# A change to a kernel

A Trainium2 kernel in raw Bass. Each change is traced through the code before it is run; then its result is given, and at the end why.

## The inputs

The reference program's inputs, by name, type and shape:

~~~text
x: float32 [4, 128, 128]
ctx_1024: float32 [4, 2048, 128]
mask_BxSxS2_bk1: bool [4, 128, 2048]
L0_xattn_Wq: float32 [128, 128]
L0_xattn_bq: float32 [128]
L0_xattn_Wk: float32 [128, 128]
L0_xattn_bk: float32 [128]
L0_xattn_Wv: float32 [128, 128]
L0_xattn_bv: float32 [128]
L0_xattn_Wo: float32 [128, 128]
L0_xattn_bo: float32 [128]
L0_attn_rms_w: float32 [128]
L0_attn_in_proj_w: float32 [128, 800]
L0_attn_in_proj_b: float32 [800]
L0_attn_conv_w: float32 [256, 4]
L0_attn_conv_b: float32 [256]
L0_attn_gate_w: float32 [256, 112]
L0_attn_gate_b: float32 [112]
L0_attn_log_dt_scale: float32 [16]
L0_attn_Q_w: float32 [256, 256]
L0_attn_readout_w: float32 [32, 256]
L0_attn_out_w: float32 [256, 128]
L0_attn_gn_w: float32 [256]
L0_attn_gn_b: float32 [256]
L0_attn_D_param: float32 [256]
L0_ffn_kernel: float32 [128, 128]
L0_ffn_bias: float32 [128]
L0_ffn_a: float32 [128, 16]
L0_ffn_b: float32 [16, 128]
~~~

## The kernel

This version passes the check below. Parts that the changes do not touch are left out, as marked.

~~~python
from contextlib import ExitStack
import concourse.bass as bass
from concourse import mybir
ALU = mybir.AluOpType
ACT = mybir.ActivationFunctionType
F32 = mybir.dt.float32
BF16 = mybir.dt.bfloat16
U8 = mybir.dt.uint8
U16 = mybir.dt.uint16
I32 = mybir.dt.int32
AX = mybir.AxisListType
P = 128
NB = 4
S = 128
DM = 128
NK = 2048
H = 16
DH = DM // H
BLK = 512
KT = BLK // P
TOK = NB * S
DI = 256
HD = DI // H
C = 4
NC = S // C
NPAIR = C * (C - 1) // 2
BIG = 1.0e30
SCALE = float(DH) ** -0.5
EPS_LN = 1e-5
EPS_RMS = 1e-6
GN = 16
LN2 = 0.6931471805599453
ONES_PAIR = 1.0 + 0x3F80 / 2.0 ** 23
NBLK = NK // BLK
UNITS = 2 * KT
ALL_MASKED = NB * (NK - BLK) // 2 * 0x0101
K_LEVEL = [0, 1, 2, 0, 1, 0]
Q_LEVEL = [0, 0, 0, 1, 1, 2]
NTERM = len(K_LEVEL)
MROW = NTERM * DH
VEC = {n: i for i, n in enumerate(
    ["bq", "bk", "rms", "xg_b0", "xg_b1", "k_b0", "k_b1", "z_b0", "z_b1", "v_b"]
    + [f"cw{i}{j}" for i in range(2) for j in range(4)]
    + ["cb0", "cb1", "gn_w0", "gn_w1", "gn_b0", "gn_b1", "d0", "d1", "gate_b", "log_dt", "freq", "sgn",
       "eps_ln", "eps_both", "root_shift", "norm_floor", "norm_eps", "one"])}
NVEC = len(VEC)
def perceiver_kernel(nc, x, ctx_t, mask, wq, wk, wv, wo, vec, rows, ident, avg, heads, w_in, w_gate, w_q, w_read,
                     w_out, ffn_w, ffn_at, ffn_b, out):
    ctx = ExitStack()
    with ctx:
        def sb(name, shape, dt=F32):
            return ctx.enter_context(nc.sbuf_tensor(name, shape, dt))
        def pb(name, shape, dt=F32):
            return ctx.enter_context(nc.psum_tensor(name, shape, dt))
        def sem(name):
            return ctx.enter_context(nc.semaphore(name))
        scratch = nc.dram_tensor("scratch", [2 * DI + 2 * H + 9 * H, TOK], F32, kind="Internal").ap()
        ROW_K, ROW_Q, ROW_V, ROW_G = 0, DI, 2 * DI, 2 * DI + 2 * H
        ROW_N = ROW_G + 7 * H
# ... lines 60 to 70 left out
        heads_sb = sb("heads_sb", [P, 2, H])
# ... lines 72 to 83 left out
        mv = sb("mv", [P, NB, 2])
        lnv = sb("lnv", [P, NB])
        rstd = sb("rstd", [P, NB])
        xn = sb("xn", [P, NB, DM])
        xn_t = sb("xn_t", [P, TOK])
        xb = sb("xb", [P, NB, DM])
        q_f = sb("q_f", [P, TOK])
# ... lines 91 to 112 left out
        def chain_view(stack, half):
            flat = stack[:, :, :].rearrange("p h k -> p (h k)").bitcast(F32)
            return flat[:, 2048 * half:2048 * (half + 1)]
# ... lines 116 to 123 left out
        SLOT = C + 1
        NS = (NC + 1) * SLOT
        bank = flat2[:, 0:(HD + 1) * NS].rearrange("p (d n) -> p d n", d=HD + 1)
        bank_c = bank.rearrange("p d (c j) -> p d c j", j=SLOT)
        at = [(HD + 1) * NS]
        def carve(n):
            at[0] += n
            return flat2[:, at[0] - n:at[0]]
# ... lines 132 to 139 left out
        squares = chain_view(k_stack[3], 0).rearrange("p (i t) -> p i t", i=4)
# ... lines 141 to 145 left out
        rq2 = sb("rq2", [P, NB])
# ... lines 147 to 163 left out
        knorm_rows = k_r[0:H, :]
        qnorm_rows = q_split[:, :, :].rearrange("p l t -> p (l t)").bitcast(F32)[0:H, 0:TOK]
        g_rows = q_r[0:7 * H, :]
        v_own, v_swap = v_flat[:, 0:S], v_flat[:, S:2 * S]
        sig_bc, sig_br = pair(v_flat, 1), pair(v_flat, 2)
# ... lines 169 to 175 left out
        T = dict(zip(names, room))
        ab, ee, uu, lnu, corr, sp = (pair(v_flat, 3 + i) for i in range(6))
# ... lines 178 to 185 left out
        gdm = sb("gdm", [P, 8])
        gdv = sb("gdv", [P, 8])
        gln = sb("gln", [P, 8])
        grs = sb("grs", [P, 8])
        gsc = sb("gsc", [P, 8])
        gbi = sb("gbi", [P, 8])
        yn = sigc
# ... lines 193 to 212 left out
        SA = [pb(f"SA{i}", [P, BLK]) for i in range(2)]
        SB = [pb(f"SB{i}", [P, 2, BLK]) for i in range(2)]
        MI = pb("MI", [P, BLK])
        OT = pb("OT", [P, BLK])
# ... lines 217 to 230 left out
        ln_var = sem("ln_var")
# ... lines 232 to 263 left out
        act_done = sem("act_done")
# ... lines 265 to 269 left out
        kp_copied = sem("kp_copied")
        vp_done = sem("vp_done")
        vp_copied = sem("vp_copied")
# ... lines 273 to 295 left out
        c1_done = sem("c1_done")
# ... lines 297 to 301 left out
        gv_done = sem("gv_done")
        grs_done = sem("grs_done")
# ... lines 304 to 319 left out
        mm_g = sem("mm_g")
# ... lines 321 to 332 left out
        g_maskset = sem("g_maskset")
        g_q = sem("g_q")
        bank_set = sem("bank_set")
        norm_copied = sem("norm_copied")
        norm_stored = sem("norm_stored")
        norm_loaded = sem("norm_loaded")
        squared = sem("squared")
        pool_done = sem("pool_done")
        phasors_done = sem("phasors_done")
        prefix_done = sem("prefix_done")
        fades_done = sem("fades_done")
        rq_done = sem("rq_done")
        rk_done = sem("rk_done")
        turn_done = sem("turn_done")
        chunks_done = sem("chunks_done")
        pool_retrieved = sem("pool_retrieved")
        norms_summed = sem("norms_summed")
# ... lines 350 to 354 left out
        dve_post = sem("dve_post")
        def col(name, n=P):
            return vec_sb[0:n, VEC[name]:VEC[name] + 1]
# ... lines 358 to 361 left out
        DVE_CHUNKS = 4
        POOL_CHUNKS = [(0, 8), (8, 8), (16, 8), (24, NC - DVE_CHUNKS - 24)]
# ... lines 364 to 381 left out
        def _(sp):
# ... lines 383 to 435 left out
            for s in range(2):
                sp.dma_start(v_own[64 * s:64 * (s + 1), :], v_src[s]).then_inc(v_loaded, 16)
                sp.dma_start(v_swap[64 * s:64 * (s + 1), :], v_src[1 - s]).then_inc(v_loaded, 16)
            sp.wait_ge(gate_copied, 1)
            sp.dma_start(scratch[ROW_G:ROW_G + 7 * H, :], g_rows).then_inc(g_stored, 16)
            sp.wait_ge(g_stored, 16)
            for s in range(2):
                sp.dma_start(g_ch[64 * s:64 * (s + 1), :, :],
                             scratch[ROW_G:ROW_G + 7 * H, :].rearrange("(h g) (b t) -> b h g t", g=7, b=NB))\
                    .then_inc(g_loaded, 16)
            for rows_of, row, copied, store, load, dst in (
                    (knorm_rows, ROW_N, norm_copied, norm_stored, norm_loaded, T["nk"]),
                    (qnorm_rows, ROW_N + H, norm_copied, norm_stored, norm_loaded, T["nq"])):
                nth = 1 if dst is T["nk"] else 2
                sp.wait_ge(copied, nth)
                sp.dma_start(scratch[row:row + H, :], rows_of).then_inc(store, 16)
                sp.wait_ge(store, 16 * nth)
                for s in range(2):
                    sp.dma_start(dst[64 * s:64 * (s + 1), :],
                                 scratch[row:row + H, :].rearrange("h (b t) -> b h t", b=NB)).then_inc(load, 16)
            sp.wait_ge(qp_copied, 2)
            sp.dma_start(scratch[ROW_Q:ROW_Q + DI, :].rearrange("(i p) t -> p i t", i=2), kq_rows[:, 2:4, :])\
                .then_inc(q_stored, 16)
            sp.wait_ge(q_stored, 16)
            for s in range(2):
                sp.dma_start(q_ch[64 * s:64 * (s + 1), :],
                             scratch[ROW_Q:ROW_Q + DI, :].rearrange("(h d) (b t) -> b h d t", d=HD, b=NB))\
                    .then_inc(q_loaded, 16)
            sp.wait_ge(res_done, 1)
            sp.dma_start(out.rearrange("b s d -> s b d"), res[:, :, :]).then_inc(stored, 16)
            sp.wait_ge(stored, 16)
        @block.gpsimd
        def _(pool):
# ... lines 469 to 490 left out
            G = nc.gpsimd
# ... lines 492 to 508 left out
            def run(ins):
                pool_n[0] += 1
                ins.then_inc(pool_done, 1)
            def settle():
                pool.wait_ge(pool_done, pool_n[0])
            def twist(re, im, dst, src, by, p0, p1):
                run(G.tensor_tensor(p0, src, by[0], ALU.mult))
                run(G.tensor_tensor(p1, src, by[1], ALU.mult))
                settle()
                run(G.tensor_tensor(re(dst), re(p0), im(p1), ALU.subtract))
                run(G.tensor_tensor(im(dst), im(p0), re(p1), ALU.add))
# ... lines 520 to 523 left out
            for r, off in enumerate((1, 2)):
                X, Y = inside[r % 2], inside[1 - r % 2]
# ... lines 526 to 535 left out
            while off < NC:
                X, Y = tot[r % 2], tot[1 - r % 2]
# ... lines 538 to 553 left out
                G.tensor_tensor(bank_c[:, 0:HD, 0:NC, 1 + j], kc[:, :, :, j],
                                fade_to_end.rearrange("p c o -> p o c").to_broadcast([P, HD, NC]), ALU.mult)\
                    .then_inc(bank_set, 1)
            pool.wait_ge(rq_done, 1)
            run(G.tensor_tensor(T["gq"][:, :], T["rq"][:, :], sig_bc[:, 1, :], ALU.mult))
            settle()
            G.tensor_tensor(T["t5"][:, :], T["gq"][:, :], ph[1][:, 0, :], ALU.mult).then_inc(turn_done, 1)
            G.tensor_tensor(T["t6"][:, :], T["gq"][:, :], ph[1][:, 1, :], ALU.mult).then_inc(turn_done, 1)
# ... lines 562 to 570 left out
        def _(act):
# ... lines 572 to 579 left out
            def k_evac(b):
                act.wait_ge(k_done, b + 1)
                src = SB[b // 2][:, b % 2, :]
                nc.scalar.activation(k_f[:, b, :], src, ACT.Identity, bias=col("bk")).then_inc(k_copied, 1)
                nc.scalar.activation(k_split[:, b, 0, :], src, ACT.Identity, bias=col("bk")).then_inc(k_copied, 1)
# ... lines 585 to 600 left out
            def v_evac(b):
                act.wait_ge(v_done, b + 1)
                nc.scalar.activation(v_ones[:, b, :, :, 0:DH],
                                     SB[b // 2][:, b % 2, :].rearrange("p (t h d) -> p t h d", t=KT, h=H), ACT.Copy)\
                    .then_inc(v_copied, 1)
# ... lines 606 to 608 left out
            def m_evac(b):
                act.wait_ge(mT_done, b + 1)
                nc.scalar.activation(m_t[:, b, :], MI[0:3 * H, 0:S // 2].bitcast(BF16), ACT.Copy).then_inc(mT_copied, 1)
            def m_stack(b):
                act.wait_ge(mT_copied, b + 1)
                act.dma_start(q_stack[MROW:MROW + 3, :, S * b:S * (b + 1)], m_t[:, b, :]).then_inc(m_stacked, 16)
# ... lines 615 to 664 left out
            def root_recip(dst, tmp, src, eps, ready, value, done, scale=1.0):
                act.wait_ge(ready, value)
                n = act_n[0] = act_n[0] + 1
                nc.scalar.activation(tmp, src, ACT.Ln, bias=eps, scale=scale).then_inc(act_done, 1)
                act.wait_ge(act_done, n)
                nc.scalar.activation(dst, tmp, ACT.Exp, scale=-0.5).then_inc(done, 1)
# ... lines 671 to 683 left out
            act.wait_ge(vp_done, 1)
            nc.scalar.activation(v_rows, SA[0][0:2 * H, :], ACT.Identity, bias=col("v_b", 2 * H)).then_inc(vp_copied, 1)
            for i in range(2):
                act.wait_ge(conv_done, i + 1)
                nc.scalar.activation(sigc[:, i, :], conv[:, i, :], ACT.Sigmoid).then_inc(sigc_done, 1)
            for i in range(2):
                act.wait_ge(z_done, i + 1)
                nc.scalar.activation(sigz[:, i, :], (SA[1], OT)[i][:, :], ACT.Sigmoid, bias=col(f"z_b{i}"))\
                    .then_inc(sigz_done, 1)
            act.wait_ge(gate_done, 1)
            nc.scalar.activation(g_rows, MI[0:7 * H, :], ACT.Identity, bias=col("gate_b", 7 * H)).then_inc(gate_copied, 1)
            for i in range(2):
                act.wait_ge(qp_done, i + 1)
                nc.scalar.activation(kq_rows[:, 2 + i, :], SB[0][:, i, :], ACT.Copy).then_inc(qp_copied, 1)
            for i, src in enumerate((SB[1][0:H, 0, :], SA[0][0:H, :])):
                act.wait_ge(norms_summed, i + 1)
                nc.scalar.activation((knorm_rows, qnorm_rows)[i], src, ACT.Copy).then_inc(norm_copied, 1)
            act.wait_ge(g_loaded, 32)
            nc.scalar.activation(sig_om[:, :], g_ch[:, 1, :], ACT.Sigmoid, scale=2.0).then_inc(sig_g, 1)
            nc.scalar.activation(sig_bc[:, :, :], g_ch[:, 2:4, :], ACT.Sigmoid).then_inc(sig_g, 1)
            nc.scalar.activation(sig_br[:, :, :], g_ch[:, 5:7, :], ACT.Sigmoid).then_inc(sig_g, 1)
            act.preload_act_table_set("natural_log_exp_and_others")
            nc.scalar.activation(ab[:, :, :], g_ch[:, 0:5:4, :], ACT.Abs).then_inc(abs_done, 1)
            act.wait_ge(abs_done, 1)
            nc.scalar.activation(ee[:, :, :], ab[:, :, :], ACT.Exp, scale=-1.0).then_inc(exp_g, 1)
            nc.scalar.activation(elds[:, :], col("log_dt"), ACT.Exp).then_inc(exp_g, 1)
            act.wait_ge(u_done, 1)
            nc.scalar.activation(lnu[:, :, :], uu[:, :, :], ACT.Ln).then_inc(ln_g, 1)
            def norm_recip(dst, tmp, src):
                nc.scalar.activation(tmp, src, ACT.Ln, scale=2.0 ** 30, bias=col("norm_floor")).then_inc(act_done, 1)
                for func, kw in ((ACT.Exp, dict(scale=0.5, bias=col("root_shift"))), (ACT.Ln, dict(bias=col("norm_eps")))):
                    act_n[0] += 1
                    act.wait_ge(act_done, act_n[0])
                    nc.scalar.activation(tmp, tmp, func, **kw).then_inc(act_done, 1)
                act_n[0] += 1
                act.wait_ge(act_done, act_n[0])
                return nc.scalar.activation(dst, tmp, ACT.Exp, scale=-1.0)
            act.wait_ge(ratio_done, 1)
            nc.scalar.activation(T["lr"][:, :], T["ratio"][:, :], ACT.Ln).then_inc(ln_g, 1)
            act.wait_ge(nsq_done, 1)
            n = act_n[0] = act_n[0] + 1
            nc.scalar.activation(T["lnsq"][:, :], T["nsq"][:, :], ACT.Ln).then_inc(act_done, 1)
            act.wait_ge(act_done, n)
            nc.scalar.activation(T["yy"][:, :], T["lnsq"][:, :], ACT.Exp, scale=-0.5).then_inc(mm_g, 1)
            act.wait_ge(ell_done, 1)
            nc.scalar.activation(T["mm"][:, :], T["ell"][:, :], ACT.Exp).then_inc(mm_g, 1)
            nc.scalar.activation(T["m2"][:, :], T["ell"][:, :], ACT.Exp, scale=2.0).then_inc(mm_g, 1)
            act.wait_ge(norm_loaded, 64)
            norm_recip(T["rk"][:, :], T["lnk"][:, :], T["nk"][:, :]).then_inc(rk_done, 1)
            act.wait_ge(c1_done, 1)
            n = act_n[0] = act_n[0] + 1
            nc.scalar.activation(T["l1"][:, :], T["c1"][:, :], ACT.Ln).then_inc(act_done, 1)
            act.wait_ge(act_done, n)
            nc.scalar.activation(T["rt"][:, :], T["l1"][:, :], ACT.Exp, scale=0.5).then_inc(mm_g, 1)
            act.wait_ge(norm_loaded, 64)
            norm_recip(T["rq"][:, :], T["lnq"][:, :], T["nq"][:, :]).then_inc(rq_done, 1)
            root_recip(grs[:, :], gln[:, :], MI[:, 8:16], col("eps_ln"), gv_done, 1, grs_done)
            for i in range(2):
                act.wait_ge(gbi_done, i + 1)
                for b in range(NB):
                    j = NB * i + b
                    nc.scalar.activation(yn[:, i, S * b:S * (b + 1)], SB[0][:, i, S * b:S * (b + 1)], ACT.Identity,
                                         scale=gsc[:, j:j + 1], bias=gbi[:, j:j + 1]).then_inc(yn_done, 1)
            root_recip(rstd[:, :], lnv[:, :], mv[:, :, 1], col("eps_ln"), ln_var, 3, ln_rstd)
            act.wait_ge(xnT_done, 3)
            nc.scalar.activation(xn_t[:, :], MI[:, :], ACT.Copy).then_inc(xnT_copied, 1)
        @block.vector
        def _(dve):
            count = [0]
            dve_done = dve_early
            def step(ins):
                count[0] += 1
                ins.then_inc(dve_done, 1)
            def link(ins):
                step(ins)
                dve.wait_ge(dve_done, count[0])
            nc.vector.memset(OT[:, :], 0.0).then_inc(ot_zeroed, 1)
            k0_filler = k_stack[0][:, :, :].rearrange("p h k -> p (h k)").bitcast(F32)
            nc.vector.memset(k0_filler[:, 0:1024], ONES_PAIR).then_inc(kst0_filled, 1)
            dve.wait_ge(s_x, 16)
            for b in range(NB):
                step(nc.vector.bn_stats(stats[:, b, :], x_sb[:, b, :]))
            dve.wait_ge(dve_done, count[0])
            for b in range(NB):
                last = nc.vector.bn_aggr(mv[:, b, :], stats[:, b, :])
                if b < NB - 1:
                    step(last)
            last.then_inc(ln_var, 1)
            dve.wait_ge(dve_done, count[0])
            nc.vector.memset(k0_filler[:, 1024:2048], ONES_PAIR).then_inc(kst0_filled, 1)
            dve.wait_ge(ln_rstd, 1)
            for b in range(NB):
                nc.vector.tensor_scalar(xn[:, b, :], x_sb[:, b, :], mv[:, b, 0:1], rstd[:, b:b + 1],
                                        ALU.subtract, ALU.mult).then_inc(xn_ready, 1)
            nc.vector.memset(k0_filler[:, 2048:4096], ONES_PAIR).then_inc(kst0_filled, 1)
            def k_levels(b):
                dve.wait_ge(k_copied, 2 * b + 2)
                link(nc.vector.tensor_tensor(k_r[:, :], k_f[:, b, :], k_split[:, b, 0, :], ALU.subtract))
                link(nc.vector.tensor_copy(k_split[:, b, 1, :], k_r[:, :]))
                nc.vector.tensor_tensor(k_split[:, b, 2, :], k_r[:, :], k_split[:, b, 1, :], ALU.subtract)\
                    .then_inc(k_split_done, 1)
                dve.wait_ge(k_split_done, b + 1)
# ... lines 786 to 795 left out
            def head_max(n):
                b, h = divmod(n, H)
                dve.wait_ge(score_done, n + 1)
                if h == 0:
                    dve.wait_ge(mask_ready, b + 1)
                if n >= 2:
                    dve.wait_ge(max_done, n - 1)
                nc.vector.tensor_tensor_reduce(junk[:, n % 2, :], SA[n % 2][:, :], mask_neg[:, b, :], 1.0, -3.0e38,
                                               ALU.add, ALU.max, mx[:, b, h:h + 1]).then_inc(max_done, 1)
            def negate_max(b):
                dve.wait_ge(max_done, H * (b + 1))
                link(nc.vector.tensor_scalar(mflag[:, :], mx[:, b, :], -0.5 * BIG, 2.0 * BIG, ALU.is_lt, ALU.mult))
                link(nc.vector.scalar_tensor_tensor(mneg[:, :], mx[:, b, :], -1.0, mflag[:, :], ALU.mult, ALU.subtract))
                link(nc.vector.tensor_copy(m_split[:, b, 0:H], mneg[:, :]))
                link(nc.vector.tensor_tensor(mrest[:, :], mneg[:, :], m_split[:, b, 0:H], ALU.subtract))
                link(nc.vector.tensor_copy(m_split[:, b, H:2 * H], mrest[:, :]))
                nc.vector.tensor_tensor(m_split[:, b, 2 * H:3 * H], mrest[:, :], m_split[:, b, H:2 * H], ALU.subtract)\
                    .then_inc(mneg_done, 1)
                dve.wait_ge(mneg_done, b + 1)
            def normalise(b):
                dve.wait_ge(oT_done, b + 1)
                o_v = MI[:, :].rearrange("p (h e) -> p h e", h=H)
                link(nc.vector.reciprocal(rden[:, :].rearrange("p (h e) -> p h e", e=1), o_v[:, :, DH:DH + 1]))
                link(nc.vector.tensor_tensor(attn[:, b % 2, :].rearrange("p (h d) -> p h d", h=H), o_v[:, :, 0:DH],
                                             rden[:, :].rearrange("p (h e) -> p h e", e=1).to_broadcast([P, H, DH]),
                                             ALU.mult))
                nc.vector.tensor_tensor(attn[:, b % 2, :], attn[:, b % 2, :], rows_sb[:, 0, :], ALU.add).then_inc(attn_done, 1)
            def residual(b):
                dve.wait_ge(wo_done, b + 1)
                dve.wait_ge(xb_done, NB)
                nc.vector.tensor_tensor(x1[:, b, :], MI[:, 0:DM], xb[:, b, :], ALU.add).then_inc(x1_done, 1)
# ... lines 827 to 840 left out
            V = nc.vector
# ... lines 842 to 937 left out
            def need(n):
                dve.wait_ge(dve_done, n)
            def run(ins):
                step(ins)
                return count[0]
            def moments(nth):
                for b in range(NB):
                    a = run(V.bn_stats(stats[:, b, :], x_src[:, b, :]))
                need(a)
                for b in range(NB):
                    a = V.bn_aggr(mv[:, b, :], stats[:, b, :])
                    if b < NB - 1:
                        step(a)
                a.then_inc(ln_var, 1)
                dve.wait_ge(ln_var, nth)
            dve.wait_ge(x1_done, NB)
            x_src = x1
            moments(2)
            dve.wait_ge(rms_done, 1)
            for b in range(NB):
                V.tensor_scalar(xr[:, b, :], x1[:, b, :], mv[:, b, 0:1], rq2[:, b:b + 1], ALU.subtract, ALU.mult)\
                    .then_inc(xn_ready, 1)
            dve.wait_ge(ln_rstd, 2)
            for b in range(NB):
                V.tensor_scalar(hn[:, b, :], x1[:, b, :], mv[:, b, 0:1], rstd[:, b:b + 1], ALU.subtract, ALU.mult)\
                    .then_inc(h2_done, 1)
            dve.wait_ge(s_late, 176)
# ... lines 965 to 991 left out
            def tt(o, x0, x1_, op):
                return run(V.tensor_tensor(o, x0, x1_, op))
# ... lines 994 to 1003 left out
            for g, products in enumerate((g0, g1)):
                run(V.tensor_reduce(gv[:, g, :, :].rearrange("p c j -> p (c j)"),
                                    products.rearrange("p d c j -> p (c j) d"), AX.X, ALU.add))
            dve.wait_ge(exp_g, 2)
            V.tensor_scalar(uu[:, :, :], ee[:, :, :], 1.0, None, ALU.add).then_inc(u_done, 1)
            dve.wait_ge(u_done, 1)
            a = run(V.scalar_tensor_tensor(corr[:, :, :], uu[:, :, :], -1.0, ee[:, :, :], ALU.add, ALU.subtract))
# ... lines 1011 to 1035 left out
            b_ = run(V.scalar_tensor_tensor(t("t2"), t("w2"), 4.0, t("n1s"), ALU.mult, ALU.add))
# ... lines 1037 to 1042 left out
            need(b_)
            V.tensor_tensor(t("nsq"), t("t2"), t("flag"), ALU.add).then_inc(nsq_done, 1)
            a = tt(t("t4"), t("n1"), t("flag"), ALU.add)
            dve.wait_ge(ln_g, 2)
            V.scalar_tensor_tensor(t("ell"), t("lr"), 4.0, sig_br[:, 1, :], ALU.mult, ALU.mult).then_inc(ell_done, 1)
            dve.wait_ge(mm_g, 1)
            dve.wait_ge(nsq_done, 1)
            a = tt(t("t5"), t("yy"), t("yy"), ALU.mult)
            need(a)
            a = tt(t("t6"), t("t5"), t("nsq"), ALU.mult)
            need(a)
            a = run(V.tensor_scalar(t("t7"), t("t6"), -0.5, 1.5, ALU.mult, ALU.add))
# ... lines 1055 to 1064 left out
            need(a)
            V.tensor_scalar(t("c1"), t("t1"), 0.0, 1.0e-6, ALU.max, ALU.add).then_inc(c1_done, 1)
            need(b_)
            V.tensor_tensor(m_three, m_pair[:, :, 0:2], mc[:, :, 2:4], ALU.mult).then_inc(fades_done, 1)
            V.tensor_tensor(coef_c[:, :, 0:1], m_pair[:, :, 0:1], m_pair[:, :, 2:3], ALU.mult).then_inc(fades_done, 1)
            dve.wait_ge(rk_done, 1)
            a = tt(t("brk"), sig_br[:, 0, :], t("rk"), ALU.mult)
            need(a)
            a = run(V.scalar_tensor_tensor(t("t3"), t("brk"), -1.0, t("mm"), ALU.mult, ALU.mult))
# ... lines 1074 to 1107 left out
            cosp, sinp = ph[1][:, 0, :], ph[1][:, 1, :]
            dve.wait_ge(v_loaded, 64)
            dve.wait_ge(mm_g, 4)
            a = tt(t("vp"), sig_bc[:, 0, :], t("rt"), ALU.mult)
            need(a)
            tt(t("t4"), t("brk"), t("vp"), ALU.mult)
            dve.wait_ge(prefix_done, 1)
# ... lines 1115 to 1162 left out
            a = run(V.tensor_tensor(gdm[:, :], gdm[:, :], gdm[:, :], ALU.mult))
            need(a)
            V.tensor_tensor(gdv[:, :], gdm[:, :], gmv[:, :, 1], ALU.add).then_inc(gdv_done, 1)
            dve.wait_ge(grs_done, 1)
            for i in range(2):
                a = run(V.tensor_scalar(gsc[:, NB * i:NB * (i + 1)], grs[:, NB * i:NB * (i + 1)], col(f"gn_w{i}"), None, ALU.mult))
            need(a)
            a = run(V.tensor_tensor(gdm[:, :], gmean[:, :], gsc[:, :], ALU.mult))
# ... lines 1171 to 1186 left out
            moments(3)
            a = run(V.tensor_tensor(res[:, :, :], x2[:, :, :],
                                    rows_sb[:, 2:3, :].to_broadcast([P, NB, DM]), ALU.add))
            dve.wait_ge(ln_rstd, 3)
            need(count[0])
            for b in range(NB):
                V.tensor_scalar(xn[:, b, :], x2[:, b, :], mv[:, b, 0:1], rstd[:, b:b + 1], ALU.subtract, ALU.mult)\
                    .then_inc(xn_ready, 1)
# ... lines 1195 to 1198 left out
        def _(pe):
            def k_project(b):
                pe.wait_ge(s_ctx[min(b, 1)], 16)
                nc.tensor.matmul(SB[b // 2][:, b % 2, :], wk_sb[:, :], ctx_sb[:, b, :], start=True, stop=True)\
                    .then_inc(k_done, 1)
            def v_project(b, dst):
                for t in range(KT):
                    last = nc.tensor.matmul(dst[:, P * t:P * (t + 1)], ctx_sb[:, b, P * t:P * (t + 1)], wv_sb[:, :],
                                            start=True, stop=True)
                last.then_inc(v_done, 1)
# ... lines 1209 to 1225 left out
            def score(n):
                b, h = divmod(n, H)
                if h == 0:
                    pe.wait_ge(k_stacked[b], 16 * NTERM)
                if n == 0:
                    pe.wait_ge(q_stacked, 16 * (NTERM // 2))
                    pe.wait_ge(q_stacked_lo, 16 * (NTERM // 2))
                if n >= 2:
                    pe.wait_ge(max_done, n - 1)
                nc.tensor.matmul(SA[n % 2][:, :], q_stack[:, h, S * b:S * (b + 1)], k_stack[b][:, h, :],
                                 start=True, stop=True).then_inc(score_done, 1)
            def turn_max(b):
                pe.wait_ge(mneg_done, b + 1)
                if b >= 2:
                    pe.wait_ge(x1_done, b - 1)
                if b == 0:
                    pe.wait_ge(xnT_copied, 1)
                nc.tensor.transpose(MI[0:3 * H, 0:S // 2].bitcast(BF16), m_split[:, b, :], id_bf[:, :]).then_inc(mT_done, 1)
# ... lines 1244 to 1291 left out
            def turn_out(b):
                pe.wait_ge(o_copied, b + 1)
                if b >= 1:
                    pe.wait_ge(x1_done, b)
                pe.wait_ge(mT_copied, b + 1)
                for g in range(4):
                    last = nc.tensor.transpose(MI[:, S * g:S * (g + 1)], o_sb[:, b % 2, S * g:S * (g + 1)], id_sb[:, :])
                last.then_inc(oT_done, 1)
            def turn_attn(b):
                pe.wait_ge(attn_done, b + 1)
                nc.tensor.transpose(MI[:, 0:S], attn[:, b % 2, :], id_sb[:, :]).then_inc(aT_done, 1)
            def project_out(b):
                pe.wait_ge(aT_copied, b + 1)
                pe.wait_ge(s_wo, 16)
                nc.tensor.matmul(MI[:, 0:DM], attn_t[:, b % 2, :], wo_sb[:, :], start=True, stop=True).then_inc(wo_done, 1)
            MM = nc.tensor.matmul
# ... lines 1308 to 1331 left out
                def values(u):
                    t, half = divmod(u, 2)
                    pe.wait_ge(unit_exp, n * UNITS + u + 1)
                    for i in range(8):
                        g, j = divmod(8 * half + i, 4)
                        last = MM(OT[32 * j:32 * j + DH + 1, S * g:S * (g + 1)], v_ones[:, 0, t, 8 * half + i, :],
                                  probs[:, u % 2, i, :], start=(t == 0 and g == 0), stop=(t == KT - 1),
                                  skip_group_check=True)
                    last.then_inc(unit_pv, 1)
# ... lines 1341 to 1402 left out
            for i in range(2):
                MM(SB[0][:, i, :], w_in_sb[:, DI + P * i:DI + P * (i + 1)], xr_t[:, :], start=True, stop=True).then_inc(xg_done, 1)
            for i in range(2):
                MM(SB[1][:, i, :], w_in_sb[:, 2 * DI + P * i:2 * DI + P * (i + 1)], xr_t[:, :], start=True, stop=True)\
                    .then_inc(kp_done, 1)
            MM(SA[0][0:2 * H, :], w_in_sb[:, 3 * DI:3 * DI + 2 * H], xr_t[:, :], start=True, stop=True).then_inc(vp_done, 1)
            MM(SA[1][:, :], w_in_sb[:, 0:P], xr_t[:, :], start=True, stop=True).then_inc(z_done, 1)
            MM(OT[:, :], w_in_sb[:, P:2 * P], xr_t[:, :], start=True, stop=True).then_inc(z_done, 1)
            for i in range(2):
                pe.wait_ge(xc_done, i + 1)
                last = MM(MI[0:7 * H, :], w_gate_sb[:, i, :], xc[:, i, :], start=(i == 0), stop=(i == 1))
            last.then_inc(gate_done, 1)
            pe.wait_ge(xg_copied, 2)
            for o in range(2):
                for i in range(2):
                    last = MM(SB[0][:, o, :], w_q_sb[:, i, P * o:P * (o + 1)], xc[:, i, :], start=(i == 0), stop=(i == 1))
                last.then_inc(qp_done, 1)
            for g in range(2):
                for i in range(2):
                    pe.wait_ge(squared, 2 * g + i + 1)
                    pe.wait_ge(kp_copied, 2)
                    pe.wait_ge(vp_copied, 1)
                    last = MM((SB[1][0:H, 0, :], SA[0][0:H, :])[g], heads_sb[:, i, :], squares[:, 2 * g + i, :], start=(i == 0),
                              stop=(i == 1))
                last.then_inc(norms_summed, 1)
            MM(SB[1][:, 1, 0:DM], fat_sb[:, :], fb_sb[:, :], start=True, stop=True).then_inc(ab_mm_done, 1)
            pe.wait_ge(parts_done, 2)
            pe.wait_ge(wrs_done, 1)
# ... lines 1431 to 1455 left out
INPUTS = ["x", "ctx_t", "mask", "wq", "wk", "wv", "wo", "vec", "rows", "ident", "avg", "heads", "w_in", "w_gate", "w_q",
          "w_read", "w_out", "ffn_w", "ffn_at", "ffn_b"]
def kernel(**inputs):
# ... lines 1459 to 1464 left out
    def put(name, v):
        cols[name][:v.shape[0], 0] = v
# ... lines 1467 to 1483 left out
    put("log_dt", np.tile(a["L0_attn_log_dt_scale"], 8))
    put("freq", np.tile((f32(1.0) / f32(10000.0) ** (np.arange(H, dtype=f32) / f32(H))).astype(f32), 8))
    put("sgn", np.repeat(np.array([-1.0, 1.0], f32), 64))
    put("eps_ln", np.full(P, EPS_LN, f32))
    put("eps_both", np.full(P, EPS_LN * EPS_RMS, f32))
    put("norm_floor", np.full(P, 1.0e-28 * 2.0 ** 30, f32))
    put("norm_eps", np.full(P, 1.0e-6, f32))
    put("one", np.ones(P, f32))
    put("root_shift", np.full(P, -15 * LN2, f32))
# ... lines 1493 to 1519 left out
    aps = [nc.dram_tensor(f"in_{k}", v.shape, mybir.dt.from_np(v.dtype), kind="ExternalInput").ap()
           for k, v in arrays.items()]
    out = nc.dram_tensor("out", (NB, S, DM), F32, kind="ExternalOutput").ap()
# ... lines 1523 to 1526 left out
~~~

## The check

Each version is built for the chip and then run in the instruction-level simulator with its race detector on. The run must end, and the outputs must be finite and agree with the reference within bounds. A version can fail by a data race, a semaphore race, a deadlock, NaN or inf, wrong values, a read of memory that it has not written, or a refusal by the build. The simulator fills memory that was never written with NaN and refuses most reads of bytes that still belong to an earlier tile. The race detector takes semaphore waits and drains, with what follows from them, as order. Queue order serves between TensorE's matmuls and transposes, except in the row-tile case below; on another engine it does not order a compute instruction's write after an earlier compute instruction's read, whatever the distance. It also counts as data races, when nothing orders them, two engines on one PSUM bank and 32-partition quadrant, reads included; two matmuls from different row tiles of one tiling mode into one bank and quadrant; and two Pool instructions in which different Q7 cores both read or both write the same 16 partitions, the cores being counted from each operand's start partition. A wait on an engine's compute instruction covers its earlier compute instructions. Most reads of SBUF or PSUM bytes last written under another tensor's name are refused, padding included.

## Change 1, to the kernel above

~~~diff
--- before.py
+++ after.py
@@ -42,7 +42,7 @@
     ["bq", "bk", "rms", "xg_b0", "xg_b1", "k_b0", "k_b1", "z_b0", "z_b1", "v_b"]
     + [f"cw{i}{j}" for i in range(2) for j in range(4)]
     + ["cb0", "cb1", "gn_w0", "gn_w1", "gn_b0", "gn_b1", "d0", "d1", "gate_b", "log_dt", "freq", "sgn",
-       "eps_ln", "eps_both", "root_shift", "norm_floor", "norm_eps", "one"])}
+       "eps_ln", "eps_both", "root_shift", "root_back", "norm_floor", "norm_eps", "one"])}
 NVEC = len(VEC)
 def perceiver_kernel(nc, x, ctx_t, mask, wq, wk, wv, wo, vec, rows, ident, avg, heads, w_in, w_gate, w_q, w_read,
                      w_out, ffn_w, ffn_at, ffn_b, out):
@@ -84,6 +84,10 @@
         mv = sb("mv", [P, NB, 2])
         lnv = sb("lnv", [P, NB])
         rstd = sb("rstd", [P, NB])
+        var_eps = sb("var_eps", [P, NB])
+        var_both = sb("var_both", [P, NB])
+        newton = sb("newton", [P, NB])
+        newton8 = sb("newton8", [P, 8])
         xn = sb("xn", [P, NB, DM])
         xn_t = sb("xn_t", [P, TOK])
         xb = sb("xb", [P, NB, DM])
@@ -186,6 +190,7 @@
         gdm = sb("gdm", [P, 8])
         gdv = sb("gdv", [P, 8])
         gln = sb("gln", [P, 8])
+        gln2 = sb("gln2", [P, 8])
         grs = sb("grs", [P, 8])
         gsc = sb("gsc", [P, 8])
         gbi = sb("gbi", [P, 8])
@@ -333,6 +338,9 @@
         g_maskset = sem("g_maskset")
         g_q = sem("g_q")
         bank_set = sem("bank_set")
+        knorm_loaded = sem("knorm_loaded")
+        kroot_done = sem("kroot_done")
+        qnorm_done = sem("qnorm_done")
         norm_copied = sem("norm_copied")
         norm_stored = sem("norm_stored")
         norm_loaded = sem("norm_loaded")
@@ -342,7 +350,6 @@
         prefix_done = sem("prefix_done")
         fades_done = sem("fades_done")
         rq_done = sem("rq_done")
-        rk_done = sem("rk_done")
         turn_done = sem("turn_done")
         chunks_done = sem("chunks_done")
         pool_retrieved = sem("pool_retrieved")
@@ -436,6 +443,12 @@
             for s in range(2):
                 sp.dma_start(v_own[64 * s:64 * (s + 1), :], v_src[s]).then_inc(v_loaded, 16)
                 sp.dma_start(v_swap[64 * s:64 * (s + 1), :], v_src[1 - s]).then_inc(v_loaded, 16)
+            sp.wait_ge(norm_copied, 1)
+            sp.dma_start(scratch[ROW_N:ROW_N + H, :], knorm_rows).then_inc(norm_stored, 16)
+            sp.wait_ge(norm_stored, 16)
+            for s in range(2):
+                sp.dma_start(T["nk"][64 * s:64 * (s + 1), :],
+                             scratch[ROW_N:ROW_N + H, :].rearrange("h (b t) -> b h t", b=NB)).then_inc(knorm_loaded, 16)
             sp.wait_ge(gate_copied, 1)
             sp.dma_start(scratch[ROW_G:ROW_G + 7 * H, :], g_rows).then_inc(g_stored, 16)
             sp.wait_ge(g_stored, 16)
@@ -443,16 +456,6 @@
                 sp.dma_start(g_ch[64 * s:64 * (s + 1), :, :],
                              scratch[ROW_G:ROW_G + 7 * H, :].rearrange("(h g) (b t) -> b h g t", g=7, b=NB))\
                     .then_inc(g_loaded, 16)
-            for rows_of, row, copied, store, load, dst in (
-                    (knorm_rows, ROW_N, norm_copied, norm_stored, norm_loaded, T["nk"]),
-                    (qnorm_rows, ROW_N + H, norm_copied, norm_stored, norm_loaded, T["nq"])):
-                nth = 1 if dst is T["nk"] else 2
-                sp.wait_ge(copied, nth)
-                sp.dma_start(scratch[row:row + H, :], rows_of).then_inc(store, 16)
-                sp.wait_ge(store, 16 * nth)
-                for s in range(2):
-                    sp.dma_start(dst[64 * s:64 * (s + 1), :],
-                                 scratch[row:row + H, :].rearrange("h (b t) -> b h t", b=NB)).then_inc(load, 16)
             sp.wait_ge(qp_copied, 2)
             sp.dma_start(scratch[ROW_Q:ROW_Q + DI, :].rearrange("(i p) t -> p i t", i=2), kq_rows[:, 2:4, :])\
                 .then_inc(q_stored, 16)
@@ -461,6 +464,12 @@
                 sp.dma_start(q_ch[64 * s:64 * (s + 1), :],
                              scratch[ROW_Q:ROW_Q + DI, :].rearrange("(h d) (b t) -> b h d t", d=HD, b=NB))\
                     .then_inc(q_loaded, 16)
+            sp.wait_ge(norm_copied, 2)
+            sp.dma_start(scratch[ROW_N + H:ROW_N + 2 * H, :], qnorm_rows).then_inc(norm_stored, 16)
+            sp.wait_ge(norm_stored, 32)
+            for s in range(2):
+                sp.dma_start(T["nq"][64 * s:64 * (s + 1), :],
+                             scratch[ROW_N + H:ROW_N + 2 * H, :].rearrange("h (b t) -> b h t", b=NB)).then_inc(norm_loaded, 16)
             sp.wait_ge(res_done, 1)
             sp.dma_start(out.rearrange("b s d -> s b d"), res[:, :, :]).then_inc(stored, 16)
             sp.wait_ge(stored, 16)
@@ -554,7 +563,22 @@
                 G.tensor_tensor(bank_c[:, 0:HD, 0:NC, 1 + j], kc[:, :, :, j],
                                 fade_to_end.rearrange("p c o -> p o c").to_broadcast([P, HD, NC]), ALU.mult)\
                     .then_inc(bank_set, 1)
+            def product(dst, x0, x1_):
+                run(G.tensor_tensor(T[dst][:, :], T[x0][:, :], T[x1_][:, :], ALU.mult))
+                settle()
             pool.wait_ge(rq_done, 1)
+            product("t7", "nq", "nrq")
+            product("t7", "t7", "nrq")
+            run(G.tensor_scalar(T["t7"][:, :], T["t7"][:, :], -0.5, 1.5, ALU.mult, ALU.add))
+            settle()
+            product("nrq", "nrq", "t7")
+            product("r2", "nq", "nrq")
+            G.tensor_scalar(T["r2"][:, :], T["r2"][:, :], 1.0e-6, 0.0, ALU.add, ALU.add).then_inc(qnorm_done, 1)
+            pool.wait_ge(rq_done, 2)
+            product("t7", "rq", "r2")
+            run(G.tensor_scalar(T["t7"][:, :], T["t7"][:, :], -1.0, 2.0, ALU.mult, ALU.add))
+            settle()
+            product("rq", "rq", "t7")
             run(G.tensor_tensor(T["gq"][:, :], T["rq"][:, :], sig_bc[:, 1, :], ALU.mult))
             settle()
             G.tensor_tensor(T["t5"][:, :], T["gq"][:, :], ph[1][:, 0, :], ALU.mult).then_inc(turn_done, 1)
@@ -690,14 +714,24 @@
                 act.wait_ge(z_done, i + 1)
                 nc.scalar.activation(sigz[:, i, :], (SA[1], OT)[i][:, :], ACT.Sigmoid, bias=col(f"z_b{i}"))\
                     .then_inc(sigz_done, 1)
+            def root_of_norm(y, tmp, src):
+                nc.scalar.activation(tmp, src, ACT.Ln, scale=2.0 ** 30, bias=col("norm_floor")).then_inc(act_done, 1)
+                act_n[0] += 1
+                act.wait_ge(act_done, act_n[0])
+                return nc.scalar.activation(y, tmp, ACT.Exp, scale=-0.5, bias=col("root_back"))
+            act.wait_ge(norms_summed, 1)
+            nc.scalar.activation(knorm_rows, SB[1][0:H, 0, :], ACT.Copy).then_inc(norm_copied, 1)
             act.wait_ge(gate_done, 1)
             nc.scalar.activation(g_rows, MI[0:7 * H, :], ACT.Identity, bias=col("gate_b", 7 * H)).then_inc(gate_copied, 1)
             for i in range(2):
                 act.wait_ge(qp_done, i + 1)
                 nc.scalar.activation(kq_rows[:, 2 + i, :], SB[0][:, i, :], ACT.Copy).then_inc(qp_copied, 1)
-            for i, src in enumerate((SB[1][0:H, 0, :], SA[0][0:H, :])):
-                act.wait_ge(norms_summed, i + 1)
-                nc.scalar.activation((knorm_rows, qnorm_rows)[i], src, ACT.Copy).then_inc(norm_copied, 1)
+            act.preload_act_table_set("natural_log_exp_and_others")
+            act.wait_ge(knorm_loaded, 32)
+            root_of_norm(T["nrm"][:, :], T["lnk"][:, :], T["nk"][:, :]).then_inc(kroot_done, 1)
+            act.preload_act_table_set("sigmoid_and_others")
+            act.wait_ge(norms_summed, 2)
+            nc.scalar.activation(qnorm_rows, SA[0][0:H, :], ACT.Copy).then_inc(norm_copied, 1)
             act.wait_ge(g_loaded, 32)
             nc.scalar.activation(sig_om[:, :], g_ch[:, 1, :], ACT.Sigmoid, scale=2.0).then_inc(sig_g, 1)
             nc.scalar.activation(sig_bc[:, :, :], g_ch[:, 2:4, :], ACT.Sigmoid).then_inc(sig_g, 1)
@@ -707,36 +741,32 @@
             act.wait_ge(abs_done, 1)
             nc.scalar.activation(ee[:, :, :], ab[:, :, :], ACT.Exp, scale=-1.0).then_inc(exp_g, 1)
             nc.scalar.activation(elds[:, :], col("log_dt"), ACT.Exp).then_inc(exp_g, 1)
+            act.preload_act_table_set("natural_log")
             act.wait_ge(u_done, 1)
             nc.scalar.activation(lnu[:, :, :], uu[:, :, :], ACT.Ln).then_inc(ln_g, 1)
-            def norm_recip(dst, tmp, src):
-                nc.scalar.activation(tmp, src, ACT.Ln, scale=2.0 ** 30, bias=col("norm_floor")).then_inc(act_done, 1)
-                for func, kw in ((ACT.Exp, dict(scale=0.5, bias=col("root_shift"))), (ACT.Ln, dict(bias=col("norm_eps")))):
-                    act_n[0] += 1
-                    act.wait_ge(act_done, act_n[0])
-                    nc.scalar.activation(tmp, tmp, func, **kw).then_inc(act_done, 1)
-                act_n[0] += 1
-                act.wait_ge(act_done, act_n[0])
-                return nc.scalar.activation(dst, tmp, ACT.Exp, scale=-1.0)
             act.wait_ge(ratio_done, 1)
             nc.scalar.activation(T["lr"][:, :], T["ratio"][:, :], ACT.Ln).then_inc(ln_g, 1)
             act.wait_ge(nsq_done, 1)
             n = act_n[0] = act_n[0] + 1
             nc.scalar.activation(T["lnsq"][:, :], T["nsq"][:, :], ACT.Ln).then_inc(act_done, 1)
-            act.wait_ge(act_done, n)
-            nc.scalar.activation(T["yy"][:, :], T["lnsq"][:, :], ACT.Exp, scale=-0.5).then_inc(mm_g, 1)
+            act.preload_act_table_set("natural_log_exp_and_others")
             act.wait_ge(ell_done, 1)
             nc.scalar.activation(T["mm"][:, :], T["ell"][:, :], ACT.Exp).then_inc(mm_g, 1)
             nc.scalar.activation(T["m2"][:, :], T["ell"][:, :], ACT.Exp, scale=2.0).then_inc(mm_g, 1)
-            act.wait_ge(norm_loaded, 64)
-            norm_recip(T["rk"][:, :], T["lnk"][:, :], T["nk"][:, :]).then_inc(rk_done, 1)
+            act.wait_ge(act_done, n)
+            nc.scalar.activation(T["yy"][:, :], T["lnsq"][:, :], ACT.Exp, scale=-0.5).then_inc(mm_g, 1)
             act.wait_ge(c1_done, 1)
             n = act_n[0] = act_n[0] + 1
             nc.scalar.activation(T["l1"][:, :], T["c1"][:, :], ACT.Ln).then_inc(act_done, 1)
             act.wait_ge(act_done, n)
-            nc.scalar.activation(T["rt"][:, :], T["l1"][:, :], ACT.Exp, scale=0.5).then_inc(mm_g, 1)
-            act.wait_ge(norm_loaded, 64)
-            norm_recip(T["rq"][:, :], T["lnq"][:, :], T["nq"][:, :]).then_inc(rq_done, 1)
+            nc.scalar.activation(T["rt"][:, :], T["l1"][:, :], ACT.Exp, scale=-0.5).then_inc(mm_g, 1)
+            act.wait_ge(norm_loaded, 32)
+            root_of_norm(T["nrq"][:, :], T["lnq"][:, :], T["nq"][:, :]).then_inc(rq_done, 1)
+            act.wait_ge(qnorm_done, 1)
+            n = act_n[0] = act_n[0] + 1
+            nc.scalar.activation(T["lnq"][:, :], T["r2"][:, :], ACT.Ln).then_inc(act_done, 1)
+            act.wait_ge(act_done, n)
+            nc.scalar.activation(T["rq"][:, :], T["lnq"][:, :], ACT.Exp, scale=-1.0).then_inc(rq_done, 1)
             root_recip(grs[:, :], gln[:, :], MI[:, 8:16], col("eps_ln"), gv_done, 1, grs_done)
             for i in range(2):
                 act.wait_ge(gbi_done, i + 1)
@@ -757,6 +787,11 @@
             def link(ins):
                 step(ins)
                 dve.wait_ge(dve_done, count[0])
+            def sharpen(y, x, tmp):
+                dve.wait_ge(dve_done, count[0])
+                link(nc.vector.tensor_tensor(tmp, x, y, ALU.mult))
+                link(nc.vector.scalar_tensor_tensor(tmp, tmp, -0.5, y, ALU.mult, ALU.mult))
+                link(nc.vector.scalar_tensor_tensor(y, tmp, 1.5, y, ALU.add, ALU.mult))
             nc.vector.memset(OT[:, :], 0.0).then_inc(ot_zeroed, 1)
             k0_filler = k_stack[0][:, :, :].rearrange("p h k -> p (h k)").bitcast(F32)
             nc.vector.memset(k0_filler[:, 0:1024], ONES_PAIR).then_inc(kst0_filled, 1)
@@ -771,7 +806,10 @@
             last.then_inc(ln_var, 1)
             dve.wait_ge(dve_done, count[0])
             nc.vector.memset(k0_filler[:, 1024:2048], ONES_PAIR).then_inc(kst0_filled, 1)
+            dve.wait_ge(ln_var, 1)
+            step(nc.vector.tensor_scalar(var_eps[:, :], mv[:, :, 1], EPS_LN, None, ALU.add))
             dve.wait_ge(ln_rstd, 1)
+            sharpen(rstd[:, :], var_eps[:, :], newton[:, :])
             for b in range(NB):
                 nc.vector.tensor_scalar(xn[:, b, :], x_sb[:, b, :], mv[:, b, 0:1], rstd[:, b:b + 1],
                                         ALU.subtract, ALU.mult).then_inc(xn_ready, 1)
@@ -953,11 +991,15 @@
             dve.wait_ge(x1_done, NB)
             x_src = x1
             moments(2)
+            run(V.tensor_scalar(var_both[:, :], mv[:, :, 1], 1.0 + EPS_RMS, EPS_LN * EPS_RMS, ALU.mult, ALU.add))
+            run(V.tensor_scalar(var_eps[:, :], mv[:, :, 1], EPS_LN, None, ALU.add))
             dve.wait_ge(rms_done, 1)
+            sharpen(rq2[:, :], var_both[:, :], newton[:, :])
             for b in range(NB):
                 V.tensor_scalar(xr[:, b, :], x1[:, b, :], mv[:, b, 0:1], rq2[:, b:b + 1], ALU.subtract, ALU.mult)\
                     .then_inc(xn_ready, 1)
             dve.wait_ge(ln_rstd, 2)
+            sharpen(rstd[:, :], var_eps[:, :], newton[:, :])
             for b in range(NB):
                 V.tensor_scalar(hn[:, b, :], x1[:, b, :], mv[:, b, 0:1], rstd[:, b:b + 1], ALU.subtract, ALU.mult)\
                     .then_inc(h2_done, 1)
@@ -1004,6 +1046,12 @@
             for g, products in enumerate((g0, g1)):
                 run(V.tensor_reduce(gv[:, g, :, :].rearrange("p c j -> p (c j)"),
                                     products.rearrange("p d c j -> p (c j) d"), AX.X, ALU.add))
+            dve.wait_ge(knorm_loaded, 32)
+            dve.wait_ge(kroot_done, 1)
+            sharpen(t("nrm"), t("nk"), t("t2"))
+            link(V.tensor_tensor(t("t2"), t("nk"), t("nrm"), ALU.mult))
+            link(V.tensor_scalar(t("t2"), t("t2"), 1.0e-6, None, ALU.add))
+            run(V.reciprocal(t("rk"), t("t2")))
             dve.wait_ge(exp_g, 2)
             V.tensor_scalar(uu[:, :, :], ee[:, :, :], 1.0, None, ALU.add).then_inc(u_done, 1)
             dve.wait_ge(u_done, 1)
@@ -1045,7 +1093,7 @@
             a = tt(t("t4"), t("n1"), t("flag"), ALU.add)
             dve.wait_ge(ln_g, 2)
             V.scalar_tensor_tensor(t("ell"), t("lr"), 4.0, sig_br[:, 1, :], ALU.mult, ALU.mult).then_inc(ell_done, 1)
-            dve.wait_ge(mm_g, 1)
+            dve.wait_ge(mm_g, 3)
             dve.wait_ge(nsq_done, 1)
             a = tt(t("t5"), t("yy"), t("yy"), ALU.mult)
             need(a)
@@ -1067,7 +1115,6 @@
             need(b_)
             V.tensor_tensor(m_three, m_pair[:, :, 0:2], mc[:, :, 2:4], ALU.mult).then_inc(fades_done, 1)
             V.tensor_tensor(coef_c[:, :, 0:1], m_pair[:, :, 0:1], m_pair[:, :, 2:3], ALU.mult).then_inc(fades_done, 1)
-            dve.wait_ge(rk_done, 1)
             a = tt(t("brk"), sig_br[:, 0, :], t("rk"), ALU.mult)
             need(a)
             a = run(V.scalar_tensor_tensor(t("t3"), t("brk"), -1.0, t("mm"), ALU.mult, ALU.mult))
@@ -1108,7 +1155,10 @@
             cosp, sinp = ph[1][:, 0, :], ph[1][:, 1, :]
             dve.wait_ge(v_loaded, 64)
             dve.wait_ge(mm_g, 4)
-            a = tt(t("vp"), sig_bc[:, 0, :], t("rt"), ALU.mult)
+            dve.wait_ge(c1_done, 1)
+            sharpen(t("rt"), t("c1"), t("t2"))
+            link(V.tensor_tensor(t("t2"), t("rt"), t("c1"), ALU.mult))
+            a = tt(t("vp"), sig_bc[:, 0, :], t("t2"), ALU.mult)
             need(a)
             tt(t("t4"), t("brk"), t("vp"), ALU.mult)
             dve.wait_ge(prefix_done, 1)
@@ -1163,7 +1213,10 @@
             a = run(V.tensor_tensor(gdm[:, :], gdm[:, :], gdm[:, :], ALU.mult))
             need(a)
             V.tensor_tensor(gdv[:, :], gdm[:, :], gmv[:, :, 1], ALU.add).then_inc(gdv_done, 1)
+            dve.wait_ge(gv_done, 1)
+            run(V.tensor_scalar(gln2[:, :], MI[:, 8:16], EPS_LN, None, ALU.add))
             dve.wait_ge(grs_done, 1)
+            sharpen(grs[:, :], gln2[:, :], newton8[:, :])
             for i in range(2):
                 a = run(V.tensor_scalar(gsc[:, NB * i:NB * (i + 1)], grs[:, NB * i:NB * (i + 1)], col(f"gn_w{i}"), None, ALU.mult))
             need(a)
@@ -1187,7 +1240,9 @@
             moments(3)
             a = run(V.tensor_tensor(res[:, :, :], x2[:, :, :],
                                     rows_sb[:, 2:3, :].to_broadcast([P, NB, DM]), ALU.add))
+            run(V.tensor_scalar(var_eps[:, :], mv[:, :, 1], EPS_LN, None, ALU.add))
             dve.wait_ge(ln_rstd, 3)
+            sharpen(rstd[:, :], var_eps[:, :], newton[:, :])
             need(count[0])
             for b in range(NB):
                 V.tensor_scalar(xn[:, b, :], x2[:, b, :], mv[:, b, 0:1], rstd[:, b:b + 1], ALU.subtract, ALU.mult)\
@@ -1409,6 +1464,11 @@
             MM(SA[1][:, :], w_in_sb[:, 0:P], xr_t[:, :], start=True, stop=True).then_inc(z_done, 1)
             MM(OT[:, :], w_in_sb[:, P:2 * P], xr_t[:, :], start=True, stop=True).then_inc(z_done, 1)
             for i in range(2):
+                pe.wait_ge(squared, 0 + i + 1)
+                pe.wait_ge(kp_copied, 2)
+                last = MM(SB[1][0:H, 0, :], heads_sb[:, i, :], squares[:, 0 + i, :], start=(i == 0), stop=(i == 1))
+            last.then_inc(norms_summed, 1)
+            for i in range(2):
                 pe.wait_ge(xc_done, i + 1)
                 last = MM(MI[0:7 * H, :], w_gate_sb[:, i, :], xc[:, i, :], start=(i == 0), stop=(i == 1))
             last.then_inc(gate_done, 1)
@@ -1417,14 +1477,11 @@
                 for i in range(2):
                     last = MM(SB[0][:, o, :], w_q_sb[:, i, P * o:P * (o + 1)], xc[:, i, :], start=(i == 0), stop=(i == 1))
                 last.then_inc(qp_done, 1)
-            for g in range(2):
-                for i in range(2):
-                    pe.wait_ge(squared, 2 * g + i + 1)
-                    pe.wait_ge(kp_copied, 2)
-                    pe.wait_ge(vp_copied, 1)
-                    last = MM((SB[1][0:H, 0, :], SA[0][0:H, :])[g], heads_sb[:, i, :], squares[:, 2 * g + i, :], start=(i == 0),
-                              stop=(i == 1))
-                last.then_inc(norms_summed, 1)
+            for i in range(2):
+                pe.wait_ge(squared, 2 + i + 1)
+                pe.wait_ge(vp_copied, 1)
+                last = MM(SA[0][0:H, :], heads_sb[:, i, :], squares[:, 2 + i, :], start=(i == 0), stop=(i == 1))
+            last.then_inc(norms_summed, 1)
             MM(SB[1][:, 1, 0:DM], fat_sb[:, :], fb_sb[:, :], start=True, stop=True).then_inc(ab_mm_done, 1)
             pe.wait_ge(parts_done, 2)
             pe.wait_ge(wrs_done, 1)
@@ -1486,6 +1543,7 @@
     put("sgn", np.repeat(np.array([-1.0, 1.0], f32), 64))
     put("eps_ln", np.full(P, EPS_LN, f32))
     put("eps_both", np.full(P, EPS_LN * EPS_RMS, f32))
+    put("root_back", np.full(P, 15 * LN2, f32))
     put("norm_floor", np.full(P, 1.0e-28 * 2.0 ** 30, f32))
     put("norm_eps", np.full(P, 1.0e-6, f32))
     put("one", np.ones(P, f32))
~~~

### Trace

1. Hunks in order.
- `VEC` gains `root_back`; `NVEC` grows by one.
- New SBUF tensors `var_eps`, `var_both`, `newton` [128,4], `newton8`, `gln2` [128,8].
- New semaphores `knorm_loaded`, `kroot_done`, `qnorm_done`; `rk_done` removed.
- SP: k-norm round trip moves ahead of the gate store; q-norm round trip moves after the q load.
- Pool: Newton steps on `T["nrq"]`, `T["rq"]`, using `T["t7"]`, `T["r2"]`, `T["nq"]`.
- ACT: `root_of_norm`, earlier `knorm_rows` copy, table preloads, `yy` after `mm`, `m2`, `rt` scale -0.5, new `rq` path.
- DVE: `sharpen`; used on `rstd`, `rq2`, `nrm`, `rt`, `grs`; `mm_g` wait 1 becomes 3; `rk` made on DVE; new read of `MI[:, 8:16]`.
- PE: k-norm matmuls into `SB[1][0:H, 0]` move before the gate matmul.
- Host: `root_back` = 15·LN2.

2. Does `sharpen` compute a Newton step? With y near x^-0.5:
- `tmp = x*y`, which is sqrt(x).
- `scalar_tensor_tensor(tmp, tmp, -0.5, y, mult, mult)` gives (tmp·-0.5)·y = -0.5·x·y², about -0.5.
- `scalar_tensor_tensor(y, tmp, 1.5, y, add, mult)` gives (1.5 - 0.5·x·y²)·y.
That is the right iteration. Each `link` waits on `dve_done`, and the opening `dve.wait_ge(dve_done, count[0])` covers the writer of x where a `step` or `run` wrote it. Whether `dve_done` and `count` are rebound between phases is in lines left out.

3. Values fed to it. `root_of_norm`: exp(-0.5·ln(2^30·n + floor) + 15·ln2) = (n + 1e-28)^-0.5. Then `nk*nrm + 1e-6` and a reciprocal equal the old 1/(sqrt(n)+1e-6). `rt` = c1^-0.5, times `c1`, gives sqrt(c1) as before. `var_both` = var·(1+EPS_RMS) + eps_both; the ACT call making `rq2` is left out. Pool: r2 = |q|+1e-6, rq·(2 - rq·r2) refines the reciprocal. No wrong value shows in printed lines.

4. The new PSUM read. DVE now runs:
`dve.wait_ge(gv_done, 1)`, then `V.tensor_scalar(gln2, MI[:, 8:16], EPS_LN, None, ALU.add)`, then `dve.wait_ge(grs_done, 1)`.
ACT runs `root_recip(grs, gln, MI[:, 8:16], col("eps_ln"), gv_done, 1, grs_done)`, whose body is `act.wait_ge(gv_done, 1)` followed by the `Ln` activation reading `MI[:, 8:16]`.
`MI` is [128, 512] fp32, 2048 bytes a partition, one bank; both reads span all four quadrants.

5. Does anything order these two reads? Both are released by the same `gv_done >= 1`.
- ACT to DVE: the `Ln` increments `act_done`, which DVE does not wait on in printed lines. DVE's `grs_done` wait would cover the `Ln`, but it stands after the DVE read. An earlier DVE wait cannot cover the `Ln`: the `Ln` follows `gv_done`, and DVE's line before its own `gv_done` wait is the `gdv_done` increment.
- DVE to ACT: the DVE read increments only `dve_done`. Between `act.wait_ge(gv_done, 1)` and the `Ln` ACT has no other wait. The waits before it (`qnorm_done`, `norm_loaded`, `c1_done`) come from instructions far earlier than the DVE read. The producer of `gv_done` cannot follow the DVE read, since DVE waits for it first.
The Trainium skill, page "PSUM — Partial Sum Buffer", states that a ScalarE read and a VectorE read on one bank and quadrant collide, raising `PSUM_COLLISION` and returning wrong data. The check counts this as a data race, reads included. Finding: an unordered ACT/DVE pair on `MI`, independent of timing.

6. Can a deadlock come earlier? PE's moved matmuls wait `squared >= 1, 2` and `kp_copied >= 2` before the gate matmul. The producer of `squared` is left out. ACT's order: sigz, `norms_summed >= 1`, `gate_done`, `qp_done`, `knorm_loaded >= 32`, `norms_summed >= 2`, `g_loaded`. PE's order: k-norm, gate, q projection, q-norm: these match. SP: `norm_copied >= 1`, `gate_copied`, `qp_copied >= 2`, `norm_copied >= 2`: again ACT's order. DVE waits `kroot_done` before `uu`; ACT gives it before it needs `u_done`. ACT's `ell_done` wait now precedes `yy`; DVE increments `ell_done` before `dve.wait_ge(mm_g, 3)`, so no cycle. Pool waits `rq_done >= 1`, increments `qnorm_done`, ACT then gives `rq_done` 2. ACT reaches `root_recip(grs…)` only after that; Pool's earlier `bank_set` work depends on DVE lines partly left out. Printed lines form no cycle.

7. Semaphore counts. `mm_g` increments come as `mm`, `m2`, `yy`, `rt`: 3 covers `yy`, 4 covers `rt`, and a wait on the third covers the first two. `knorm_loaded` and `norm_loaded` each take two DMAs, 32, waited in full. `norm_stored`: SP waits 16 before issuing the second store, then 32, so each value has one meaning. `rq_done` 1 and 2 are separated by `qnorm_done`. `act_n` rises once per `act_done` increment in `root_of_norm`, matching its single `Ln`.

8. Moved writes.
- `knorm_rows` is `k_r[0:H]`, now written right after `norms_summed >= 1`; its printed DVE users `k_levels` precede `x1_done`, from which the PE projections descend. 
- The k-norm matmul overwrites `SB[1]` bank 0 after `kp_copied >= 2`, which covers ACT's evacuation; the dropped `vp_copied` wait guarded `SA[0]` and stays on the q-norm group.
- `T["nk"]` and `T["lnk"]` are written earlier than before, and `T["nrm"]` is newly written. The layout of `room` and the list `names` are left out, so both an alias with live data and the presence of keys `nrm`, `nrq`, `r2` cannot be read off.

9. Shared temporaries. Pool writes `T["t7"]` after `rq_done >= 1`. That follows ACT's `act.wait_ge(c1_done, 1)`, which covers DVE's printed write of `t7`, earlier in DVE order. Later DVE uses of `t7` or `r2` are left out and could hold an earlier race. Pool reads `T["nq"]` after `rq_done`, which follows `norm_loaded >= 32`. ACT rewrites `T["lnq"]` after `qnorm_done`, which descends from the `Exp` that read it. In `sharpen(t("nrm"), …)` the opening full wait covers earlier counted readers of `t2`. `t2` in the `rt` step follows `c1_done`, covering the `nsq` read.

10. `rstd` and `var_eps`. First use: `ln_var >= 1` orders the `mv` read, `ln_rstd >= 1` the in-place update. ACT's next write of `rstd` waits on `ln_var`, a later DVE increment, which covers `sharpen`. `var_eps` rewrites follow linked readers. In `moments(2)` and `moments(3)`, `dve.wait_ge(ln_var, nth)` covers `mv`. Each new tensor is written before it is read.

11. Legality. Pool's new operands are SBUF tiles of `T`; `gln2` takes one PSUM input on DVE, allowed. The set `natural_log` is not among those the Trainium skill's page "ScalarE: Activation LUTs" lists, and that list is partial, so a refusal there stays a small open risk. Only `Ln` runs under it.

12. Weighing. Build risks (`natural_log`, missing `T` keys) and unseen aliases or cycles are possible but not shown. The pair of step 5 is unordered on every schedule that reaches the group norm: DVE's read of `MI[:, 8:16]` against ACT's `Ln` on the same bank and quadrants. An earlier hidden race would be of the same kind. The forecast is a data race by PSUM bank conflict.

Verdict before the run: it fails with a data race (chance of passing: 5 in 100).

### Result

The version failed with a data race.

~~~text
PsumBankConflict: PSUM bank conflict (core 0): Activation READ(MI) and the earlier DVE READ(MI) both use PSUM bank 6, partitions 0-31, and nothing orders them: the earlier instruction is DVE instruction #693 and engine Activation is only synchronized with DVE instructions through #692.
Prior Instruction I-1971 : DVE TensorScalarPtr wait:S[gv_done]>=1 out=[dt.float32@gln2_set:[[8, 128], [1, 8]]] in=[dt.float32@MI_set+8:[[512, 128], [1, 8]], 0.00001] op0=AluOpType.add reverse0=False op1=AluOpType.bypass reverse1=False apply_transpose=False is_tensor_scalar_addr=False is_scalar_tensor_tensor=False is_tensor_tensor_scan=False negate_second_output=False  update:S[dve_post]++1
Current Instruction I-733 : ACT Activation wait:S[gv_done]>=1 out=[dt.float32@gln_set:[[8, 128], [1, 8]]] in=[dt.float32@MI_set+8:[[512, 128], [1, 8]], dt.float32@vec_sb_set+30:[[37, 128], [1, 1]], 1, 0] func=ActivationFunctionType.Ln  update:S[act_done]++1
~~~

## Trying a fix

Step 5 found it. DVE instruction #693, the new `gln2` read of `MI[:, 8:16]`, and ACT's `Ln` wait only for `gv_done`; Activation is synchronized through #692. Both use bank 6. A repair can order the pair; the existing `grs_done` wait covers `Ln` if the read follows it.

~~~diff
--- before.py
+++ after.py
@@ -1215,6 +1215,6 @@
             V.tensor_tensor(gdv[:, :], gdm[:, :], gmv[:, :, 1], ALU.add).then_inc(gdv_done, 1)
             dve.wait_ge(gv_done, 1)
+            dve.wait_ge(grs_done, 1)
             run(V.tensor_scalar(gln2[:, :], MI[:, 8:16], EPS_LN, None, ALU.add))
-            dve.wait_ge(grs_done, 1)
             sharpen(grs[:, :], gln2[:, :], newton8[:, :])
             for i in range(2):
~~~

`grs_done` comes from ACT's `Exp`, after its `Ln`, so waiting for it puts the DVE read behind the `Ln`. The opening wait of `sharpen` still covers the `gln2` write. No count changes, and ACT needs nothing from DVE between `gv_done` and `grs_done`, so no cycle arises. The open risk is a later left-out write or read of `MI` ordered only after `grs_done`, or a fault in the last part that the first run never reached. A pass is likely. Chance of passing: 87 in 100.

The patched version passed the check.

The run confirms that reading `MI[:, 8:16]` on DVE after the `grs_done` wait removes the race, and that the check finds nothing later; the patched version was not run on a chip. The patch cures the fault and keeps every part of the change. It gives up the overlap of the `gln2` step with ACT's `Ln` and `Exp`. Making ACT wait for that DVE read before its `Ln` would order the pair too.

## Why change 1 failed

The rule: two engines may not use one PSUM bank and quadrant unordered, reads included. The check applies it, and the Trainium skill, "PSUM — Partial Sum Buffer", agrees. The `root_recip` line also stands in the passing kernel, where no printed DVE line read `MI[:, 8:16]` beside it.

A chip would be harmed when the reads overlap, which the shared release invites: that page reports wrong read data for ScalarE against VectorE reads (not run for this kernel).

The trace in hindsight. Steps 4 and 5 decided it, and they hold. The run of the patched version settles the build doubts of steps 8 and 11: `natural_log` and the keys `nrm`, `nrq`, `r2` were accepted. The message's `dve_post` shows the rebinding left open in step 2. Steps 6, 8, 9 and 10 rested partly on left-out lines (`squared`, `room`, later `t7` uses, the second `rstd` write). The patched version keeps those lines, so the simulator found no cycle, alias or race there.

To carry over. When a change makes one engine access a PSUM bank and quadrant that another engine also accesses, reads included, check whether one access waits, directly or through a chain of other waits, for the other access or for a later compute instruction or drain of that engine. Waits of both engines on the same producer semaphore do not by themselves order the two accesses.
